# A change to a kernel

A Trainium2 kernel in raw Bass. Each change is traced through the code before it is run; then its result is given, and at the end why.

## The inputs

From the reference program:

~~~python
kernel_name = 'mk_cond_seq_d1_seqx_r2_4bd396'
~~~

The reference program's inputs, by name, type and shape:

~~~text
x: float32 [8, 1024, 512]
cond_1024: float32 [8, 512]
L0_cond_Wqkv: float32 [512, 1536]
L0_cond_Wproj: float32 [512, 512]
L0_cond_bproj: float32 [512]
L0_cond_W1: float32 [512, 2048]
L0_cond_b1: float32 [2048]
L0_cond_W2: float32 [2048, 512]
L0_cond_b2: float32 [512]
L0_cond_g1: float32 [512]
L0_cond_be1: float32 [512]
L0_cond_g2: float32 [512]
L0_cond_be2: float32 [512]
L0_cond_Wada: float32 [512, 3072]
L0_cond_bada: float32 [3072]
~~~

## The kernel

This version passes the check below. Parts that the changes do not touch are left out, as marked.

~~~python
from contextlib import ExitStack
import concourse.bass as bass
from concourse import mybir
ALU = mybir.AluOpType
ACT = mybir.ActivationFunctionType
AX_X = mybir.AxisListType.X
F32 = mybir.dt.float32
F32R = mybir.dt.float32r
BF16 = mybir.dt.bfloat16
P = 128
EPS = 1e-5
MASKED = -1e30
# ... lines 13 to 16 left out
NCH = 20
SLOTS = NCH // 2
BODY_STEPS = 2 * NCH
BODY_SLOTS = 2 * SLOTS
ERING = 8
SRING = 2
XB = 512
NXR = XB // P
AHEAD = 3
A_TURNS = 4
A_NQK, A_NV = 8, 4
A_ITEMS = A_NQK + A_NV
A_MM = 12
A_SHARES = ((6, 0, 6), (2, 8, 2), (6, 0, 6), (1, 5, 1, 5), (2, 8, 2), (5, 1, 5, 1)) * 2
A_STORE_LAG = 2
LATE_END, HIGH_LATE, LOW_LATE, STORE_LATE = 5, 2, 3, 4
Q, K = 0, 1
HIGH = (1, 0)
LOW = (0, 1)
QK_RING = 4
# ... lines 37 to 57 left out
INVERT_AT, INVERT_FIRST_AT = {5: (0,), 7: (1,), 14: (2,), 15: (3,)}, {6: (0,), 7: (1,), 14: (2,), 15: (3,)}
PROJECT_AT = (4, 5)
RESIDUAL_AT = (5, 6)
STATS_AT, RSTD_AT, NORM_AT, TURN2_AT, MODULATE2_AT, REST_AT = 7, 8, 9, {9: (0,), 10: (1,), 11: (2,), 12: (3,)}, 12, 15
ROWS_HI_AT, ROWS_LO_AT = 13, 14
TURN2_SECOND_AT, SOONER = {9: (0, 1), 10: (2,), 11: (3,)}, 1
FINISH_AT = OUT_LAG - 1
FIRST_LOAD_AT, FIRST_GATES_AT, FIRST_RELOAD_AT = 12, 20, 30
FIRST_PROJECT_AT, FIRST_RSTD_AT, FIRST_MODULATE_AT = (25, 26), 28, 37
FIRST_HIDDEN = 2
LAST_OUT = ((13, 0), (14, 0), (13, 1), (15, 0), (14, 1), (15, 1))
W2_SHIFT, W2_EARLY, W2_EARLY_AT = 4, 2, 36
PIECE_BODY = 13
PIECE_AT = {7: 0, 15: 1, 23: 2, 31: 3}
PIECE_LOW_LAG = 2
SMALL = sum(-(-n // 8) * 8 for n in (128, 64, 64, 32, 24, 8, 4, 4, 32, 64, 32, 128))
def score_chunks():
    out = []
    for quarter in reversed(range(4)):
        for kt in range(2 * quarter + 2):
            q0 = max(QUART * quarter, P * kt)
            out.append((quarter, kt, q0, QUART * (quarter + 1) - q0))
    return out
MAXES = (
    (((4, 0, 0, 512),), None),
    (((5, 0, 0, 512),), None),
    (((6, 0, 0, 512),), None),
    (((0, 0, 0, 128), (2, 0, 0, 384)), slice(0, 4, 3)),
    (((1, 0, 0, 256), (5, 1, 512, 256)), slice(1, 4, 2)),
    (((7, 1, 512, 512),), slice(3, 4)),
    (((3, 0, 0, 512),), slice(3, 4)),
    (((4, 1, 512, 128), (6, 1, 512, 384)), slice(0, 4, 3)),
    (((7, 0, 0, 512),), None),
)
NMX = len(MAXES)
MASKED_PIECES = [n for n, (_, diag) in enumerate(MAXES) if diag is not None]
def placed(chunks):
    return [(*chunk, sum(c[3] for c in chunks[:n])) for n, chunk in enumerate(chunks)]
CHUNKS = score_chunks()
# ... lines 97 to 103 stand in the diff
    groups = SUM_GROUPS[with_a]
    n = next(n for n, g in enumerate(groups) if i in g)
    last = groups[n - SRING][-1]
    return (h * len(groups) + n) % SRING, groups[n], last if n >= SRING else last - SLOTS
SUMS_END = {with_a: [g[-1] for g in groups] for with_a, groups in SUM_GROUPS.items()}
assert all({groups[-2][-1], groups[-1][-1]} <= set(DIAG_SLOTS) and groups[-1] == (9,) for groups in SUM_GROUPS.values())
LAST_SLOT = {CHUNKS[2 * i][0]: i for i in DIAG_SLOTS}
assert len(CHUNKS) == NCH and SLOTS % SRING == 0
assert sorted((qt, part) for chunks, _ in MAXES for qt, part, _, _ in chunks) == \
    [(qt, part) for qt in range(8) for part in range(1 + qt // 4)]
def item_at(s):
    for n, shares in enumerate(A_SHARES):
        if s < len(shares):
            return n, sum(shares[:s]), sum(shares[:s + 1])
        s -= len(shares)
    return None
def item_ended(s):
    at = item_at(s) if s >= 0 else None
    return at[0] if at and at[2] == A_MM and at[1] < A_MM else None
def mod_place(n, half):
    return (32 * (2 * n + half), 0, 0) if n < 2 else (32 * (n - 2), 1, 256 * half)
def wait(eng, sem, value):
    if isinstance(value, int) and value <= 0:
        return
    eng.wait_ge(sem, value)
def build(nc, x, cond, Wqkv, Wproj, bproj, W1, b1, W2, b2, g1, be1, g2, be2, Wada, bada, out):
    B, T, D = x.shape
    H, HD = 16, 32
    F = W1.shape[1]
    KT = D // P
    FT = F // P
    ROWS = B * T
    QK3 = 3 * D
    SCALE = float(HD) ** -0.5
    IPB = H // GH
    NIT = B * IPB
# ... lines 140 to 152 left out
    with ExitStack() as keep:
        sems = {}
        def sem(name):
            if name not in sems:
                sems[name] = keep.enter_context(nc.semaphore(name))
            return sems[name]
        def sb(stack, name, shape, dt=F32):
            return stack.enter_context(nc.sbuf_tensor(name, shape, dt))
        def sb_full_low(stack, name, shape):
            with nc.sbuf_tensor(name + "_full", shape, F32) as full:
                pass
            return full, sb(stack, name + "_l", shape, F32R)
# ... lines 165 to 177 left out
        qk_hl = sb(att, "qk_hl", [P, QK_RING, 2, XB])
        vout = sb(att, "vout", [P, V_RING, D])
        with nc.sbuf_tensor("wada", [P, 6, KT, D], F32) as wada:
# ... lines 181 to 253 left out
        qk_stored = [sem(f"qk_stored{s}") for s in range(QK_RING)]
        v_stored = [sem(f"v_stored{s}") for s in range(V_RING)]
        o_stored = [sem(f"o_stored{s}") for s in range(2)]
        A_NLO = A_NQK
# ... lines 258 to 267 left out
        def mod_turned(n, k):
            at = mod_place(n, k // 2)[0]
            return psS[:, at // 32, k * B:(k + 1) * B]
# ... lines 271 to 278 left out
        def normalised(ia):
            return xn_first if isinstance(ia, int) and ia <= AHEAD else xin[:]
        def modulated(ia, k):
            return normalised(ia).rearrange("p r (k c) -> p k r c", k=KT)[:, k]
        def ended(u, s, with_a, after_a):
            if s >= 0:
                return (u + AHEAD, item_ended(s)) if with_a and item_ended(s) is not None else None
            return (u - 1 + AHEAD, item_ended(s + BODY_STEPS)) if after_a and item_ended(s + BODY_STEPS) is not None \
                else None
        def formed(u, s, lag, late, with_a, after_a):
            if (s - late) % NCH == LATE_END:
                return ended(u, s - late, with_a, after_a)
            return ended(u, s - lag, with_a, after_a) if (s - lag) % NCH != LATE_END else None
        def item_bank(n, alone):
            return n % 2 if alone and n <= TURN_AFTER_ALONE[0] else 1
        def turn_bank(ia, k, alone):
            return 1 if not alone else 0 if ia > 0 else k % 2
        def key_cols(kt, par):
            c = P * kt + (T if kt < 2 and par else 0)
            return slice(c, c + P)
        block = keep.enter_context(nc.Block())
        @block.sync
        def _(sp):
            sp.dma_start(csb[:], cond).then_inc(sem("cond_loaded"), 16)
            for n in range(2):
                sp.dma_start(wada[:, n], wa_v[:, :, n * D:(n + 1) * D]).then_inc(sem(f"wada_loaded{n}"), 16)
            def load_x(ia, r):
                if r == 0:
                    if isinstance(ia, int) and ia <= AHEAD + 1:
                        wait(sp, sem("xn_ready"), ia)
                    else:
                        sp.wait_ge(sem("xm_lo"), ia * KT)
                    past(sp, "sp")
                sp.dma_start(xin[:, r], x_rows[bass.ds(ia * XB + r * P, P)]).then_inc(sem(f"x_loaded{r}"), 16)
            for r in range(NXR):
                load_x(0, r)
            for c in range(3):
                sp.dma_start(wqkv[:, :, c * D:(c + 1) * D], wq_v[:, :, c * D:(c + 1) * D])\
                  .then_inc(sem(f"wqkv_loaded{c}"), 16)
            for r in range(NXR):
                load_x(1, r)
            for n in range(2, 6):
                sp.dma_start(wada[:, n], wa_v[:, :, n * D:(n + 1) * D]).then_inc(sem(f"wada_loaded{n}"), 16)
            def store_gates():
                for n in (2, 5):
                    at, part, _ = mod_place(n, 0)
                    sp.wait_ge(sem("mod_ready"), n + 3)
                    past(sp, "sp")
                    sp.dma_start(mod_dram[n], mod[at:at + B, part]).then_inc(sem("mod_stored"), 16)
            def a_store(ia, n):
                sp.wait_ge(sem("a_lo_done"), ia * A_NLO + n + 1)
                past(sp, "sp")
                sp.dma_start(qk_dram[n % 2, n // 2, :, :, bass.ds(ia * XB, XB)],
                             qk_hl[:, n % QK_RING]).then_inc(qk_stored[n % QK_RING], 16)
            def o_store(u, it, n):
                i = u * 2 + it
                b, hg = i // IPB, i % IPB
                sp.wait_ge(sem("o_copied"), i * 4 + n + 1)
                past(sp, "sp")
                cols = bass.ds(b * T + QUART * (3 - n), QUART)
                sp.dma_start(o_dram[bass.ds(hg * P, P), cols], o_sb[:, n % 2, 0:QUART]).then_inc(o_stored[n % 2], 16)
                sp.dma_start(s_dram[bass.ds(hg * GH, GH), cols], o_sb[0:P:HD, n % 2, QUART:2 * QUART])\
                  .then_inc(o_stored[n % 2], 16)
            def load_rows(u, ahead, p, kind, tile, cols, done):
                b, hg = group(u, ahead)
                src = qk_dram[kind, hg].rearrange("(j c) s r -> j c s r", j=GH) if isinstance(u, int) else \
                    qk_dram[kind, bass.ds(hg, 1)].rearrange("a (j c) s r -> (a j) c s r", j=GH)
                src = src[:, :, :, bass.ds(b * T + QUART * p, QUART)]
                sp.dma_start(tile[0:2 * HD, :, cols].bitcast(F32), src.rearrange("j c s r -> (c s) j r"))\
                  .then_inc(done[p], 16)
                sp.dma_start(tile[2 * HD:3 * HD, :, cols].bitcast(F32),
                             src[:, :, HIGH[kind]].rearrange("j c r -> c j r")).then_inc(done[p], 16)
            def load_k(u, ahead, p):
                wait(sp, sem("scores_ready"),
                     u * (2 * BODY_STEPS) + (ahead - 1) * (2 * NCH) + (4 * (LAST_SLOT[p] + 1) if p else 0))
                past(sp, "sp")
                c = QUART * p if p or ahead % 2 == 0 else T
                load_rows(u, ahead, p, K, kst, slice(c, c + QUART), k_loaded)
            def load_q(u, ahead, p):
                wait(sp, sem("scores_ready"), u * (2 * BODY_STEPS) + (ahead - 1) * (2 * NCH) + 4 * (LAST_SLOT[p] + 1))
                past(sp, "sp")
                c = QUART * (p % 2)
                load_rows(u, ahead, p, Q, qst[:, p // 2], slice(c, c + QUART), q_loaded)
            def load_max(u, ahead):
                b, hg = group(u, ahead)
                if isinstance(u, int) and u == 0 and ahead < 2:
                    own = {2 * hg + kind: 2 + 1 for kind in (Q, K)}
                else:
                    own = dict.fromkeys(range(QK_RING), (b + 1) * (2 * A_NQK // QK_RING))
                for s, stores in own.items():
# ... lines 369 to 372 left out
                for tile, kind in ((kmx, K), (qmx, Q)):
                    src = qk_dram[kind, hg, :, HIGH[kind]] if isinstance(u, int) else \
                        qk_dram[kind, bass.ds(hg, 1), :, HIGH[kind]].rearrange("a p r -> (a p) r")
                    sp.dma_start(tile[:, ahead % 2, :].bitcast(F32), src[:, bass.ds(b * T, T)])\
                      .then_inc(max_loaded[ahead % 2], 16)
            def load_v(u, ahead):
# ... lines 379 to 382 left out
                wait(sp, sem("pv_done"), u * BODY_SLOTS + (ahead - 1) * SLOTS)
# ... lines 384 to 386 left out
            for n in range(A_NQK):
# ... lines 388 to 393 left out
            for n in range(A_NQK):
# ... lines 395 to 411 left out
            for n in range(2, A_NQK):
# ... lines 413 to 422 left out
            def load_gate(dst, m, u, done):
                b = u // IPB
                src = mod_dram[m, b] if isinstance(u, int) else \
# ... lines 426 to 435 left out
            def load_gate2(u, par):
                wait(sp, sem("y_added"), 2 * (u - 1) if not isinstance(u, int) or u > 0 else 0)
# ... lines 438 to 454 left out
            def load_first_gates():
                for n in range(QK_RING):
                    sp.wait_ge(qk_stored[n], NXB * A_NQK // QK_RING * 16)
# ... lines 458 to 464 left out
            def load_piece(u, q):
                n = (u - PIECE_BODY) * 4 + q
                sp.wait_ge(sem("a_formed"), NXB * A_ITEMS)
                if isinstance(u, int) and u == NU - 1:
# ... lines 469 to 474 left out
            def body(u, with_a, with_ln, after_a, pieces):
                last = isinstance(u, int) and u == NU - 1
                for s in range(BODY_STEPS):
# ... lines 478 to 492 left out
                    if r in O_STORE_AT:
                        back, n = O_STORE_AT[r]
                        if not (isinstance(u, int) and u == 0 and h < back):
                            o_store(u, h - back, n)
                    item = formed(u, s, A_STORE_LAG, STORE_LATE, with_a, after_a)
                    if item and item[1] < A_NQK:
                        a_store(*item)
# ... lines 500 to 519 left out
            sp.wait_ge(sem("pv_done"), NIT * SLOTS)
# ... lines 521 to 544 left out
        def _(pe):
# ... lines 546 to 551 left out
            def modulation(first, end):
# ... lines 553 to 556 left out
                for k in range(KT):
                    for n, half in jobs:
                        at, part, c = mod_place(n, half or 0)
                        cols = slice(0, D) if half is None else slice(256 * half, 256 * (half + 1))
                        w = cols.stop - cols.start
                        mm = pe.matmul(psT[at:at + B, part, c:c + w], sT[:, k, :], wada[:, n, k, cols],
                                       start=(k == 0), stop=(k == KT - 1), skip_group_check=True)
                mm.then_inc(sem("mod_formed"), 1)
            def mod_turn(shift, scale, ready):
                pe.wait_ge(sem("mod_ready"), ready)
                for n in (shift, scale):
                    for k in range(KT):
                        at, part, first = mod_place(n, k // 2)
                        mm = pe.transpose(mod_turned(n, k), mod[at:at + B, part, first + k % 2 * P:first + (k % 2 + 1) * P],
                                          ident[at:at + B, at:at + B])
# ... lines 572 to 574 left out
            def a_turn(ia, k, alone):
# ... lines 576 to 578 left out
                if not alone:
                    pe.wait_ge(sem("a_copied"), (ia - 1) * A_ITEMS + TURN_AFTER[k])
                elif ia > 0 and k == 0:
                    pe.wait_ge(sem("a_copied"), (ia - 1) * A_ITEMS + TURN_AFTER_ALONE[0])
# ... lines 583 to 589 left out
            def a_item(ia, n, first, end, alone, turns):
                bank = item_bank(n, alone)
                if first == 0:
# ... lines 593 to 596 left out
                    elif alone and n == 1:
                        pe.wait_ge(sem("a_copied"), ia * A_ITEMS)
                    elif alone and n <= TURN_AFTER_ALONE[0]:
                        pe.wait_ge(sem("a_copied"), ia * A_ITEMS + n - 1)
                    elif turns and n in TURN_AFTER:
                        pe.wait_ge(sem("a_modulated"), (ia + 1) * A_TURNS + TURN_AFTER.index(n) + 1)
                    else:
                        pe.wait_ge(sem("a_copied"), ia * A_ITEMS + n)
                for q in range(first, end):
# ... lines 606 to 609 left out
                    if n < A_NQK:
# ... lines 611 to 613 left out
                    else:
                        m = n - A_NQK
                        a, w = ((xm_h, wqkv_h), (xm_h, wqkv_l), (xm_l, wqkv_h))[q % 3]
                        mm = pe.matmul(psA[:, bank, :], a[:, k, m * P:(m + 1) * P], w[:, k, 2 * D:3 * D], **ends)
                    if n == A_ITEMS - 1 and q % 3 == 2 and k < KT - 1:
# ... lines 619 to 621 left out
            def max_item(u, ahead, n, masks):
# ... lines 623 to 634 left out
                if masks and diag is not None:
                    for h in range(GH):
                        at = psS[:, h].rearrange("p (j c) -> p j c", c=P)[:, diag]
                        mm = pe.matmul(at, ident_b[:], mask_b[:].to_broadcast([P, len(chunks) if diag.step else 1, P]),
# ... lines 639 to 661 left out
            def added_sums(u, t, with_a):
                h, i = divmod(t, SLOTS)
                place, slots, _ = sum_place(h, i, with_a)
                pe.wait_ge(sem("added"), (u * 2 + h) * SLOTS + i + 1)
# ... lines 666 to 671 left out
            def values(u, t):
                if t < 0:
                    u, t = u - 1, t + BODY_SLOTS
                h, i = divmod(t, SLOTS)
# ... lines 676 to 694 left out
            def diagonal_sums(u, t):
# ... lines 696 to 698 left out
                h, i = divmod(t, SLOTS)
                it = u * 2 + h
                if i in DIAG_SLOTS:
# ... lines 702 to 707 left out
                    pe.wait_ge(sem("added"), it * SLOTS + i + 1)
# ... lines 709 to 715 left out
            def project(u, par, r):
                if isinstance(u, int) and u == 0 and r == 0:
# ... lines 718 to 720 left out
                wait(pe, sem("gated"), NR * (u - 1) + r + 1 if not isinstance(u, int) or u > 0 else 0)
# ... lines 722 to 728 left out
            def body(u, with_a, with_ln):
                last = isinstance(u, int) and u == NU - 1
                for s in range(BODY_STEPS):
# ... lines 732 to 737 left out
                    sums = slot and s // 2 >= 2 and (s // 2 - 2) % SLOTS in [i for i in SUMS_END[with_a] if i not in DIAG_SLOTS]
# ... lines 739 to 747 left out
                    at = item_at(s) if with_a else None
                    late = s % 2 == 1 and at is not None and at[1] == 0
                    if at and not late:
                        a_item(u + AHEAD, *at, False, with_ln)
# ... lines 752 to 765 left out
                    if late:
                        a_item(u + AHEAD, *at, False, with_ln)
# ... lines 768 to 771 left out
            for ia in range(AHEAD):
                for n in range(A_ITEMS):
                    if ia == 0 and n < 2:
                        pe.wait_ge(sem("wqkv_lo"), n + 1)
                    if ia == 0 and n == A_NQK:
# ... lines 777 to 800 left out
            def hidden(u, par, m):
                if m == 0:
                    pe.wait_ge(sem("rows_lo"), u + 1)
                if isinstance(u, int) and u == 0 and m == 0:
                    pe.wait_ge(sem("exp_done"), NU * BODY_STEPS * 2)
                if isinstance(u, int) and u == 0 and m == 2:
# ... lines 807 to 815 left out
            def mlp_rows(u, m, r):
                if m == 0:
                    wait(pe, sem("gated2"), 2 * u - 1 + r if not isinstance(u, int) or u > 0 else 0)
# ... lines 819 to 823 left out
            def mlp_out(u, m):
                if isinstance(u, int) and u == 0 and m % 2 == 0:
# ... lines 826 to 830 left out
            def rows(u, par, prepare):
                for m in range(FT):
                    if not (isinstance(u, int) and u == 0 and m < FIRST_HIDDEN):
# ... lines 834 to 839 left out
                    elif not (isinstance(u, int) and u == 0):
# ... lines 841 to 852 left out
            for m, r in LAST_OUT:
                pe.wait_ge(sem("h_lo"), (NA - 1) * FT + m + 1)
                mm = mlp_rows(NA - 1, m, r)
                if m == FT - 1:
                    mm.then_inc(sem("last_done"), 1)
        @block.scalar
        def _(act):
            def load_bada(n, half):
                at, part, c = mod_place(n, half or 0)
                cols = slice(n * D, (n + 1) * D) if half is None else slice(n * D + 256 * half, n * D + 256 * (half + 1))
                act.dma_start(bada_sb[at:at + B, part, c:c + cols.stop - cols.start], bada[cols].partition_broadcast(B))\
                   .then_inc(sem(f"bada_loaded{part}"), 16)
            for n in range(2):
                for half in range(2):
                    load_bada(n, half)
            for n, v in enumerate((g1, be1, g2, be2)):
                act.dma_start(gb[:, n], v).then_inc(sem("small_loaded"), 16)
            act.wait_ge(sem("cond_turned"), 1)
            act.activation(silu[:, 0], psA[:, 0, 0:KT * B], ACT.Exp, scale=-1.0).then_inc(sem("cond_exp"), 1)
            act.dma_start(b1c[:], b1).then_inc(sem("small_loaded"), 16)
            for n in range(2, 6):
                load_bada(n, None)
            def a_modulate(ia, k, alone):
                b = ia // 2
                act.wait_ge(sem("a_turned"), ia * A_TURNS + k + 1)
                ca, cb = (coef[:, w, b, k:k + 1] if isinstance(ia, int) else
                          coef[:, w, bass.ds(b, 1), k] for w in (0, 1))
                act.activation(modulated(ia, k), psA[:, turn_bank(ia, k, alone), :].rearrange("p (r c) -> p r c", c=P),
                               ACT.Identity, scale=ca, bias=cb).then_inc(sem("a_modulated"), 1)
            def a_copy(ia, n, alone):
                if n < A_NQK:
                    wait(act, qk_stored[n % QK_RING], (ia * (A_NQK // QK_RING) + n // QK_RING) * 16)
                    dst, src = qk_hl[:, n % QK_RING, LOW[n % 2]], psA[:, item_bank(n, alone), :]
                else:
                    m = n - A_NQK
                    wait(act, v_stored[m % V_RING], (ia * (A_NV // V_RING) + m // V_RING) * 16)
# ... lines 889 to 894 stand in the diff
                if s % 2 == 0:
                    wait(act, sem("pv_done"), u * BODY_SLOTS + s // 2 - 2)
                    wait(act, sem("added"), u * BODY_SLOTS + s // 2 - 3)
                for hp in range(2):
                    act.wait_ge(sem("scores_ready"), (u * BODY_STEPS + s) * 2 + hp + 1)
                    act.activation(e[:, s % ERING, 2 * hp:2 * hp + 2, 0:w], score_bank(s, hp, with_a)[:, :, 0:w],
                                   ACT.Exp, scale=SCALE).then_inc(sem("exp_done"), 1)
            def o_copy(u, it, n):
                i = u * 2 + it
                wait(act, o_stored[n % 2], i * 64 + n // 2 * 32)
                act.wait_ge(sem("pv_done"), i * SLOTS + LAST_SLOT[3 - n] + 1)
                act.activation(o_sb[:, n % 2, :], psO, ACT.Copy).then_inc(sem("o_copied"), 1)
            def piece_high(u, q):
                n = (u - PIECE_BODY) * 4 + q
                act.wait_ge(sem(f"w1p_loaded{q}"), (u - PIECE_BODY + 1) * 16)
                act.activation(wa_h[:, bass.ds(n, 1)], wa[:, bass.ds(n, 1)], ACT.Copy)\
                   .then_inc(sem("w1p_hi"), 1)
            def v_store(ia, n):
                m = n - A_NQK
                act.wait_ge(sem("a_copied"), ia * A_ITEMS + n + 1)
                past(act, "act")
                act.dma_start(v_dram[bass.ds(ia * XB + m * P, P)], vout[:, m]).then_inc(v_stored[m], 16)
            def place_max(u, ahead, half):
                wait(act, sem("scores_ready"),
                     u * (2 * BODY_STEPS) + (ahead - 1) * (2 * NCH) + 4 * (LAST_SLOT[2 * half] + 1))
                act.wait_ge(sem("m_turned"), u * 2 + ahead + 1)
                past(act, "act")
                act.dma_start(qst[96:97, half].rearrange("a j q -> a (j q)").bitcast(F32),
                              m_row[16 * half:16 * half + 16, :].bitcast(F32)).then_inc(m_loaded[half], 16)
            def modulate2(u, par):
                b = u // IPB
                act.wait_ge(sem("turned2"), 4 * u + 4)
                for k in range(KT):
                    ca, cb = (coef[:, w, b, k:k + 1] if isinstance(u, int) else
                              coef[:, w, bass.ds(b, 1), k] for w in (2, 3))
                    a = act.activation(a_full[par][:, k, :], a_full[par][:, k, :], ACT.Identity, scale=ca, bias=cb)
                a.then_inc(sem("y2_done"), 1)
            def w2_high(n):
                if n == 0:
                    act.wait_ge(sem("pv_done"), NIT * SLOTS - 2)
                    act.wait_ge(sem("added"), NIT * SLOTS - 2)
                if n == W2_EARLY:
                    act.wait_ge(sem("added"), NIT * SLOTS)
                act.wait_ge(sem(f"w2_loaded{n}"), 16)
                act.activation(w2_piece(w2_h, n), w2_piece(w2_full, n), ACT.Copy).then_inc(sem("w2_hi"), 1)
            def body(u, with_a, with_ln, after_a, pieces):
                last = isinstance(u, int) and u == NU - 1
                for s in range(BODY_STEPS):
                    h, r = divmod(s, NCH)
                    if r in O_COPY_AT:
                        back, n = O_COPY_AT[r]
                        if not (isinstance(u, int) and u == 0 and h < back):
                            o_copy(u, h - back, n)
                    exps(u, s, with_a)
# ... lines 949 to 954 stand in the diff
                        a_copy(u + AHEAD, item_ended(s), False)
                    if with_ln and s in TURN_AT:
                        a_modulate(u + AHEAD + 1, TURN_AT.index(s), False)
                    if s in PIECE_AT and PIECE_AT[s] < pieces:
                        piece_high(u, PIECE_AT[s])
                    if last and s == FIRST_MODULATE_AT:
                        act.wait_ge(sem("small_loaded"), 5 * 16)
                        modulate2(0, 0)
            def wqkv_high(c):
# ... lines 964 to 973 stand in the diff
                a_modulate(0, k, True)
            for c in (1, 2):
                wqkv_high(c)
            for ia in range(AHEAD):
# ... lines 978 to 984 stand in the diff
                        a_modulate(ia + 1, TURN_AFTER_ALONE.index(n), True)
                    if (ia, n) == PLACE_ALONE_AT:
                        place_max(0, 0, 1)
                v_store(ia, A_ITEMS - 1)
            act.wait_ge(sem("masks_ready"), 1)
            act.activation(mask_b[:], mask_q[:, 0], ACT.Copy).then_inc(sem("products_ready"), 1)
            act.wait_ge(sem("ident_ready"), 1)
            act.activation(ident_b[:], ident[:], ACT.Copy).then_inc(sem("products_ready"), 1)
            body(0, True, True, False, 0)
            for u in range(1, NU - AHEAD - 1):
                body(u, True, True, True, 0)
            body(NU - AHEAD - 1, True, False, True, 0)
            body(NU - AHEAD, False, False, True, 4)
            body(NU - 2, False, False, False, 4)
            body(NU - 1, False, False, False, 2)
            o_copy(NU - 1, 1, 2)
            act.preload_act_table(ACT.Gelu)
            w2_high(0)
            o_copy(NU - 1, 1, 3)
            def gelu(u, m):
                wait(act, sem("mlp_done"), u * FT + m - 3)
                act.wait_ge(sem("hidden_ready"), u * FT + m + 1)
                act.activation(h_full[:, m % 4, :], psH[:, m % 4, 0:RA], ACT.Gelu, bias=b1c[:, m:m + 1])\
                   .then_inc(sem("gelu_done"), 1)
            def rows(u, par, prepare):
                for m in range(FT):
                    if isinstance(u, int) and u == 0 and m % 2 == 1 and m + 1 < FT:
                        w2_high((m + 1) // 2)
                    gelu(u, m)
                    if prepare and m == MODULATE2_AT - (SOONER if isinstance(u, int) and u == 0 else 0):
                        modulate2(u + 1, 1 - par)
            for par in range(2):
                rows(par, par, True)
            with act.Fori(1, NA // 2 - 1) as uu:
                for par in range(2):
# ... lines 1020 to 1023 left out
        def _(dve):
# ... lines 1025 to 1032 left out
            def wqkv_low(c):
                dve.wait_ge(sem("wqkv_hi"), c + 1)
                cols = slice(c * D, (c + 1) * D)
                dve.tensor_tensor(wqkv_l[:, :, cols], wqkv[:, :, cols], wqkv_h[:, :, cols].bitcast(F32),
                                  ALU.subtract).then_inc(sem("wqkv_lo"), 1)
            def modulation(part, w):
                dve.wait_ge(sem(f"bada_loaded{part}"), 4 * 16)
                dve.wait_ge(sem("mod_formed"), part + 1)
                for at in range(0, P, 32):
                    dve.tensor_tensor(mod[at:at + B, part, 0:w], psT[at:at + B, part, 0:w], bada_sb[at:at + B, part, 0:w],
# ... lines 1043 to 1052 left out
                       .then_inc(sem("coef_ready"), 1)
            def ln_stats(ia, r):
                dve.wait_ge(sem(f"x_loaded{r}"), 16 * (ia + 1))
                dve.bn_stats(stats[:, r], xin[:, r]).then_inc(sem("ln_stats"), 1)
            def ln_aggregate(ia):
                for r in range(NXR):
                    dve.wait_ge(sem("ln_stats"), ia * NXR + r + 1)
                    past(dve, "dve")
                    dve.bn_aggr(aggr[:, r], stats[:, r]).then_inc(sem("ln_aggr"), 1)
                dve.wait_ge(sem("ln_aggr"), ia * NXR + NXR)
                dve.tensor_scalar_add(veps[:], aggr[:, :, 1], EPS).then_inc(sem("ln_veps"), 1)
            def normalise(ia, r):
                dve.wait_ge(sem("ln_rstd"), ia + 1)
                if isinstance(ia, int) and 0 < ia <= AHEAD:
                    dve.wait_ge(sem("xm_lo"), ia * KT)
                a = dve.tensor_scalar(normalised(ia)[:, r], xin[:, r], aggr[:, r, 0:1], rstd[:, r:r + 1],
                                      ALU.subtract, ALU.mult)
                if r == NXR - 1:
                    a.then_inc(sem("xn_ready"), 1)
            def layer_norm(ia):
                for r in range(NXR):
                    ln_stats(ia, r)
                ln_aggregate(ia)
                if ia == 0:
                    modulation(0, 256)
                for r in range(NXR):
                    normalise(ia, r)
            def a_split(ia, k):
                dve.wait_ge(sem("a_modulated"), ia * A_TURNS + k + 1)
                if not (isinstance(ia, int) and ia == 0):
                    past(dve, "dve")
                    if k < KT - 1:
                        dve.wait_ge(sem("xm_freed"), (ia - 1) * (KT - 1) + k + 1)
                    else:
                        dve.wait_ge(sem("a_formed"), ia * A_ITEMS)
                high, low = (t[:, k].rearrange("p (r c) -> p r c", c=P) for t in (xm_h, xm_l))
# ... lines 1089 to 1100 stand in the diff
                if n == 0:
                    wait(dve, sem("max_joined"), i)
                dve.wait_ge(sem("max_formed"), i * NMX + n + 1)
                if masks and diag is not None:
                    at = psS[:].rearrange("p h (j c) -> p h j c", c=P)[:, :, diag]
                    dve.tensor_tensor(at, at, mask_q[:].to_broadcast([P, GH, len(chunks), P]), ALU.add)\
                       .then_inc(sem("max_masked"), 1)
                    dve.wait_ge(sem("max_masked"), i * len(MASKED_PIECES) + MASKED_PIECES.index(n) + 1)
                for qt, part, _, w, col in placed(chunks):
                    reduce = dve.tensor_reduce(mx[:, part, :, qt], psS[:, :, col:col + w], AX_X, ALU.max)
                reduce.then_inc(sem("max_reduced"), 1)
            def max_join(u, ahead):
                i = u * 2 + ahead
                dve.wait_ge(sem("max_reduced"), i * NMX + NMX)
                first, second = (mx[:, part].rearrange("p h (s t) -> p s h t", s=2) for part in range(2))
                dve.tensor_tensor(mxc[:], first, second, ALU.max).then_inc(sem("max_joined"), 1)
            def max_row(u, ahead):
                i = u * 2 + ahead
                for s in range(2):
                    wait(dve, m_loaded[s], i * 16)
                dve.wait_ge(sem("max_turned"), i + 1)
                dve.tensor_copy(m_row[:], psS[0:GH * KTN, 0, 0:P]).then_inc(sem("m_turned"), 1)
            def body(u, with_a, with_ln, after_a):
                last = isinstance(u, int) and u == NU - 1
                for s in range(BODY_STEPS):
                    h, r = divmod(s, NCH)
                    if r == JOIN_AT and not (last and h == 1):
                        max_join(u, h + 1)
                    if r == MAX_TURN_AT and not (last and h == 1):
                        max_row(u, h + 1)
                    if with_a and s == SPLIT_LAST_AT and not (isinstance(u, int) and u == 0):
                        a_split(u + AHEAD, KT - 1)
                    if with_ln and s in SPLIT_AT:
                        a_split(u + AHEAD + 1, SPLIT_AT[s])
                    if r in MAX_AT:
# ... lines 1136 to 1144 stand in the diff
                        ln_aggregate(u + AHEAD + 1)
                    if with_ln and s in LN_NORM_AT:
                        normalise(u + AHEAD + 1, LN_NORM_AT.index(s))
            layer_norm(0)
            dve.wait_ge(sem("small_loaded"), 5 * 16)
            coefficients(0, 0, 1)
            wqkv_low(0)
            for k in range(KT):
                a_split(0, k)
            wqkv_low(1)
            dve.wait_ge(sem("mx_set"), 1)
            dve.wait_ge(sem("masks_ready"), 1)
            for ia in range(AHEAD):
                for n in range(A_ITEMS):
                    if (ia, n) in MAX_ALONE_AT:
                        max_item(0, *MAX_ALONE_AT[ia, n], True)
                    if (ia, n) == TURN_ALONE_AT:
                        max_join(0, 0)
                        max_row(0, 0)
                    if n == 3 and ia < AHEAD - 1:
                        layer_norm(ia + 1)
                    if (ia, n) == (0, MOD_FORM_AT + 1):
                        modulation(1, D)
                    if (ia, n) == (1, 0):
                        coefficients(1, 3, 4)
                    if (ia, n) == (AHEAD - 1, 2):
                        for r in range(NXR):
                            ln_stats(AHEAD, r)
                        ln_aggregate(AHEAD)
                    if (ia, n) == (AHEAD - 1, 4):
                        for r in range(NXR):
                            normalise(AHEAD, r)
                    if n == A_ITEMS - 1:
                        for k in range(KT - 1):
                            a_split(ia + 1, k)
                a_split(ia + 1, KT - 1)
# ... lines 1181 to 1190 left out
            def attended(u, par):
                dve.wait_ge(sem("sums_inverted"), KT * (u + 1))
                wait(dve, sem("hidden_ready"), (u - 1) * FT if not isinstance(u, int) or u > 1 else 0)
                dve.tensor_tensor(a_full[par][:], oin[:, 0], oin[:, 1], ALU.mult)\
                   .then_inc(sem("att_ready"), 1)
            def attended_split(u, par):
# ... lines 1197 to 1199 left out
                dve.tensor_tensor(a_l[par][:], a_full[par][:], a_h[par][:].bitcast(F32), ALU.subtract)\
# ... lines 1201 to 1208 left out
            def residual(u, par, r):
# ... lines 1210 to 1213 left out
                if r == 0:
                    dve.wait_ge(sem("xc_based"), u + 1)
                    wait(dve, sem(f"out_stored{par}"), (u // 2) * 16 if isinstance(u, int) else u * 8 - 8 * par)
# ... lines 1217 to 1228 left out
            def norm(u, par):
                dve.wait_ge(sem("ln2_rstd"), u + 1)
                for r in range(NR):
                    a = dve.tensor_scalar(xc[:, r], x1[par][:, r], aggr2[:, r, 0:1], rstd2[:, r:r + 1],
                                          ALU.subtract, ALU.mult)
# ... lines 1234 to 1251 left out
            def rows_low(u, par):
                dve.wait_ge(sem("rows_hi"), u + 1)
                dve.tensor_tensor(a_l[par][:], a_full[par][:], a_h[par][:].bitcast(F32), ALU.subtract)\
# ... lines 1255 to 1276 left out
            def prepare_step(u, par, m):
                second = isinstance(u, int) and u == 1
# ... lines 1279 to 1301 left out
            def rows(u, par, prepare, inverts):
                for m in range(FT):
                    hidden_high(u, m)
                    if m == FINISH_AT and not (isinstance(u, int) and u == 0):
                        finish(u - 1, 1 - par)
                    if isinstance(u, int) and u == 0 and m == 0:
# ... lines 1308 to 1311 left out
                    at = INVERT_FIRST_AT if isinstance(u, int) and u == 0 else INVERT_AT
                    for k in at.get(m, ()) if inverts else ():
# ... lines 1314 to 1330 left out
        def _(pool):
# ... lines 1332 to 1344 left out
            def low(dst, full, high):
                return pool.tensor_tensor(dst, full, high.bitcast(F32), ALU.subtract)
# ... lines 1347 to 1349 left out
            def a_low(ia, n):
                if n < A_NQK:
                    pool.wait_ge(sem("qk_hi"), ia * A_NQK + n + 1)
                    at = qk_hl[:, n % QK_RING, LOW[n % 2]]
                    pool.tensor_tensor(at.bitcast(F32R), at, qk_hl[:, n % QK_RING, HIGH[n % 2]],
                                       ALU.subtract).then_inc(sem("a_lo_done"), 1)
            def mask(u, s):
                if s % NCH in DIAG:
                    pool.wait_ge(sem("exp_done"), (u * BODY_STEPS + s) * 2 + 2)
                    past(pool, "pool")
                    at = e[:, s % ERING, :, 0:P]
                    pool.affine_select(out=at, in_=at, compare_op=ALU.is_ge, fill=0.0, base=0,
                                       pattern=[[0, GH], [1, P]], channel_multiplier=-1).then_inc(sem("masked"), 1)
            def half_add(u, t, with_a):
                h, i = divmod(t, SLOTS)
# ... lines 1365 to 1371 left out
                    pool.tensor_tensor(es[:, place], es[:, place], e[:, 2 * t % ERING], ALU.add)\
                        .then_inc(sem("half_added"), 1)
            def add(u, t, with_a):
                h, i = divmod(t, SLOTS)
                place, slots, last = sum_place(h, i, with_a)
                first, second, to = e[:, 2 * t % ERING], e[:, (2 * t + 1) % ERING], es[:, place]
                if i in DIAG_SLOTS:
                    pool.wait_ge(sem("masked"), (u * 2 + h) * len(DIAG) + 2 * DIAG_SLOTS.index(i) + 2)
                    first, second, to = first[:, :, P:QUART], second[:, :, 0:P], to[:, :, 0:P]
                else:
                    pool.wait_ge(sem("exp_done"), (u * BODY_STEPS + 2 * t + 2) * 2)
                if i != slots[0]:
                    pool.wait_ge(sem("half_added"), (u * 2 + h) * HALF_ADDS + HALF_ADDED.index(i) + 1)
                    if i in DIAG_SLOTS:
                        to = es[:, place, :, P:QUART]
                    pool.tensor_tensor(to, to, second, ALU.add).then_inc(sem("added"), 1)
                    return
                if last % SLOTS in DIAG_SLOTS:
                    wait(pool, sem("pv_done"), u * BODY_SLOTS + h * SLOTS + last + 1)
                else:
                    wait(pool, sem("summed"), (u * 2 + h) * len(OTHER_SLOTS) + OTHER_SLOTS.index(last) + 1)
                past(pool, "pool")
                pool.tensor_tensor(to, first, second, ALU.add).then_inc(sem("added"), 1)
            def piece_low(u, q, part):
                n = (u - PIECE_BODY) * 4 + q
                cols = slice(part * 512, (part + 1) * 512)
                pool.wait_ge(sem("w1p_hi"), n + 1)
                low(wa_l[:, bass.ds(n, 1), cols], wa[:, bass.ds(n, 1), cols], wa_h[:, bass.ds(n, 1), cols])\
                    .then_inc(sem("w1p_lo"), 1)
            def rstd_2(u):
                pool.wait_ge(sem("ln2_veps"), u + 1)
                pool.tensor_tensor(rstd2[:], veps2[:], power[:, 0:NR], ALU.pow).then_inc(sem("ln2_rstd"), 1)
            def body(u, with_a, with_ln, after_a, pieces):
                for s in range(BODY_STEPS):
                    mask(u, s)
                    if s % 2 == 0:
# ... lines 1408 to 1416 stand in the diff
                        rstd_2(0)
                    for part in range(2):
                        q = PIECE_AT.get(s - PIECE_LOW_LAG - 2 * part)
                        if q is not None and q < pieces:
                            piece_low(u, q, part)
            a_rstd(0)
            pool.wait_ge(sem("wqkv_hi"), 3)
            for k in range(KT):
                low(wqkv_l[:, k, 2 * D:3 * D], wqkv[:, k, 2 * D:3 * D], wqkv_h[:, k, 2 * D:3 * D])\
                    .then_inc(sem("wqkv_lo_pool"), 1)
            for ia in range(AHEAD):
                for n in range(A_ITEMS):
                    if n == 3:
                        a_rstd(ia + 1)
                    a_low(ia, n)
            pool.wait_ge(sem("xm_lo"), (AHEAD + 1) * KT)
            past(pool, "pool")
            body(0, True, True, False, 0)
            with pool.Fori(1, NU - AHEAD - 1) as u:
                body(u, True, True, True, 0)
            body(NU - AHEAD - 1, True, False, True, 0)
            body(NU - AHEAD, False, False, True, 4)
            body(NU - 2, False, False, False, 4)
            body(NU - 1, False, False, False, 2)
            def w2_low(n):
                pool.wait_ge(sem("w2_hi"), n + 1)
                low(w2_piece(w2_l, n), w2_piece(w2_full, n), w2_piece(w2_h, n)).then_inc(sem("w2_lo"), 1)
            def hidden_low(u, m):
                pool.wait_ge(sem("h_hi"), u * FT + m + 1)
                low(h_l[:, m % 4, :], h_full[:, m % 4, :], h_h[:, m % 4, :]).then_inc(sem("h_lo"), 1)
            def rows(u, prepare):
                for m in range(FT):
                    hidden_low(u, m)
                    if isinstance(u, int) and u == 0 and m % 2 == 1 and m + 1 < FT:
                        w2_low((m + 1) // 2)
# ... lines 1452 to 1483 left out
~~~

## The check

Each version is built for the chip and then run in the instruction-level simulator with its race detector on. The run must end, and the outputs must be finite and agree with the reference within bounds. A version can fail by a data race, a semaphore race, a deadlock, NaN or inf, wrong values, a read of memory that it has not written, or a refusal by the build. The simulator fills memory that was never written with NaN and refuses most reads of bytes that still belong to an earlier tile.

## Change 1, to the kernel above

~~~diff
--- before.py
+++ after.py
@@ -97,7 +97,7 @@
 DIAG = [c for c, (_, kt, q0, _) in enumerate(CHUNKS) if q0 == P * kt]
 DIAG_SLOTS = [i for i in range(SLOTS) if 2 * i in DIAG]
 OTHER_SLOTS = [i for i in range(SLOTS) if i not in DIAG_SLOTS]
-SUM_GROUPS = {True: [(0, 1, 2), (3,), (4, 5)] + [(i,) for i in range(6, SLOTS)], False: [(i,) for i in range(SLOTS)]}
+SUM_GROUPS = {True: [(0, 1, 2, 3), (4, 5, 6), (7, 8), (9,)], False: [(i,) for i in range(SLOTS)]}
 HALF_ADDED = [i for g in SUM_GROUPS[True] for i in g[1:]]
 HALF_ADDS = len(HALF_ADDED)
 def sum_place(h, i, with_a):
@@ -889,6 +889,10 @@
                     dst, src = vout[:, m % V_RING], psA[:, item_bank(n, alone), :]
                 act.wait_ge(sem("a_formed"), ia * A_ITEMS + n + 1)
                 act.activation(dst, src, ACT.Copy).then_inc(sem("a_copied"), 1)
+            def a_high(ia, n):
+                act.wait_ge(sem("a_copied"), ia * A_ITEMS + n + 1)
+                act.activation(qk_hl[:, n % QK_RING, HIGH[n % 2]].bitcast(F32R), qk_hl[:, n % QK_RING, LOW[n % 2]],
+                               ACT.Copy).then_inc(sem("qk_hi"), 1)
             def exps(u, s, with_a):
                 c = s % NCH
                 w = CHUNKS[c][3]
@@ -949,6 +953,9 @@
                     item = ended(u, s - 1, with_a, after_a)
                     if item and item[1] >= A_NQK:
                         v_store(*item)
+                    item = formed(u, s, 1, HIGH_LATE, with_a, after_a)
+                    if item and item[1] < A_NQK:
+                        a_high(*item)
                     if r in PLACE_AT and not (last and h + PLACE_AT[r][0] == 2):
                         place_max(u, h + PLACE_AT[r][0], PLACE_AT[r][1])
                     if with_a and item_ended(s) is not None:
@@ -964,10 +971,6 @@
                 act.wait_ge(sem(f"wqkv_loaded{c}"), 16)
                 cols = slice(c * D, (c + 1) * D)
                 act.activation(wqkv_h[:, :, cols], wqkv[:, :, cols], ACT.Copy).then_inc(sem("wqkv_hi"), 1)
-            def a_high_alone(ia, n):
-                act.wait_ge(sem("a_copied"), ia * A_ITEMS + n + 1)
-                act.activation(qk_hl[:, n % QK_RING, HIGH[n % 2]].bitcast(F32R), qk_hl[:, n % QK_RING, LOW[n % 2]],
-                               ACT.Copy).then_inc(sem("qk_hi"), 1)
             wqkv_high(0)
             act.wait_ge(sem("coef_ready"), KT)
             for k in range(A_TURNS):
@@ -978,7 +981,7 @@
                 for n in range(A_ITEMS):
                     a_copy(ia, n, True)
                     if n < A_NQK:
-                        a_high_alone(ia, n)
+                        a_high(ia, n)
                     if n > A_NQK:
                         v_store(ia, n - 1)
                     if n in TURN_AFTER_ALONE:
@@ -1089,12 +1092,12 @@
                 dve.tensor_copy(high, modulated(ia, k)).then_inc(sem("xm_hi"), 1)
                 dve.wait_ge(sem("xm_hi"), ia * KT + k + 1)
                 dve.tensor_tensor(low, modulated(ia, k), high.bitcast(F32), ALU.subtract).then_inc(sem("xm_lo"), 1)
-            def a_high(ia, n):
+            def a_low(ia, n):
                 if n < A_NQK:
-                    dve.wait_ge(sem("a_copied"), ia * A_ITEMS + n + 1)
-                    full = qk_hl[:, n % QK_RING, LOW[n % 2]]
-                    dve.tensor_tensor(qk_hl[:, n % QK_RING, HIGH[n % 2]].bitcast(F32R), full, full, ALU.max)\
-                       .then_inc(sem("qk_hi"), 1)
+                    dve.wait_ge(sem("qk_hi"), ia * A_NQK + n + 1)
+                    at = qk_hl[:, n % QK_RING, LOW[n % 2]]
+                    dve.tensor_tensor(at.bitcast(F32R), at, qk_hl[:, n % QK_RING, HIGH[n % 2]],
+                                      ALU.subtract).then_inc(sem("a_lo_done"), 1)
             def max_item(u, ahead, n, masks):
                 i = u * 2 + ahead
                 chunks, diag = MAXES[n]
@@ -1136,9 +1139,9 @@
                         d, n = MAX_AT[r]
                         if not (last and h + d >= 2):
                             max_item(u, h + d, n, with_a)
-                    item = formed(u, s, 1, HIGH_LATE, with_a, after_a)
+                    item = formed(u, s, 1, LOW_LATE, with_a, after_a)
                     if item:
-                        a_high(*item)
+                        a_low(*item)
                     if with_ln and s in LN_STATS_AT:
                         ln_stats(u + AHEAD + 1, LN_STATS_AT.index(s))
                     if with_ln and s == LN_AGGR_AT:
@@ -1408,9 +1411,6 @@
                         half_add(u, s // 2, with_a)
                     else:
                         add(u, s // 2, with_a)
-                    item = formed(u, s, 1, LOW_LATE, with_a, after_a)
-                    if item:
-                        a_low(*item)
                     if with_ln and s == LN_AGGR_AT:
                         a_rstd(u + AHEAD + 1)
                     if isinstance(u, int) and u == NU - 1 and s == FIRST_RSTD_AT:
~~~

### Trace

1. Hunks in order.
 - `SUM_GROUPS[True]` becomes `(0,1,2,3),(4,5,6),(7,8),(9,)`. It touches `es` places and the counts of `half_added`, `added`, `summed` and `pv_done`.
 - ACT gains a general `a_high`: it reads LOW and writes HIGH of `qk_hl`, waits on `a_copied` and increments `qk_hi`.
 - ACT `body` calls `a_high` at `formed(u, s, 1, HIGH_LATE, ...)`.
 - `a_high_alone` is removed and its prologue call renamed.
 - DVE `a_high` is replaced by `a_low`: it waits on `qk_hi` and increments `a_lo_done`.
 - DVE `body` calls `a_low` at LOW_LATE.
 - Pool `body` loses `a_low`; the Pool prologue keeps it.

2. Import-time asserts. `score_chunks()` gives quarter 3 chunks 0-7, quarter 2 chunks 8-13, quarter 1 chunks 14-17 and quarter 0 chunks 18-19. DIAG is 6,7,12,13,16,17,18,19, so DIAG_SLOTS is 3,6,8,9 and OTHER_SLOTS is 0,1,2,4,5,7. The last two group ends are 8 and 9, both diagonal, and the last group is `(9,)`. The assert holds. Each group stays within one quarter: slots 0-3, 4-6, 7-8 and 9.

3. Ring places. There are four groups, so `(h * 4 + n) % 2` is n % 2. Group 0 reuses the place of group 2 of the previous h, ending at 8: `last - SLOTS` = -2, and -2 % 10 = 8, diagonal. Group 1 follows slot 9. Group 2 follows slot 3, and group 3 follows slot 6. At the switch to bodies without A, slot 0 takes place 0 after slot 8 (place 0), and slot 1 takes place 1 after slot 9 (place 1). The places agree.

4. Does `add` give the right sum when a group ends on a diagonal slot? Slot 3: chunk 6 has q0 = 768 and width 256, chunk 7 has q0 = 896 and width 128. The half add puts all 256 columns of chunk 6 on `es`. Then `to = es[:, place, :, P:QUART]` takes `second[:, :, 0:P]`. Columns 896 to 1023 are the right ones. For group `(9,)` the old short form runs. HALF_ADDED is 1,2,3,5,6,8 and HALF_ADDS is 6, and the waits use the same index.

5. Does the half add of a diagonal slot read chunk 6 before its mask? `mask(u, s)` stands before `half_add` at the same even s, but Pool program order is no barrier between its cores. Masking and addition use the same partitions here; the waits inside `half_add` are in the omitted part. Open, with no printed line against it.

6. PE side. SUMS_END[True] is 3,6,8,9, so the filtered `sums` list is empty and `diagonal_sums` has to consume every group. Its body is omitted. `summed` is waited on in bodies without A at `(u * 2 + h) * 6 + index + 1`, an absolute count, so the earlier bodies must have raised it for the other slots too. In the old grouping an added sum closed slots 2, 5 and 7. Who raises `summed` for a group with a diagonal end is not printed. The dead branch in `add` for diagonal members shows the code was shaped for such groups, but that is no proof.

7. ACT `a_high` bytes. `a_copy` at the end step s waits on `qk_stored` for the slot, then writes LOW. `a_high` one step later waits `a_copied >= ia * A_ITEMS + n + 1`, so the copy has landed. HIGH was last read by the same store `a_copy` waited for. ACTIVATE Copy from SBUF to an F32R view is the form used in the prologue. Legal.

8. DVE `a_low` bytes. It waits `qk_hi >= ia * 8 + n + 1`, so ACT has read LOW and written HIGH. It overwrites LOW in place at equal positions. The store waits on `a_lo_done`. The V items are excluded by `n < A_NQK`. Both inputs are whole-partition SBUF operands of one tile.

9. Could the ACT-DVE step tie deadlock? Item 0 of ia 3 has shares (6,0,6) and ends at s = 2. ACT copies at 2, and highs at 3 after `exps(3)`. DVE lows at 3, and SP stores at 4. In ACT step 3 the printed waits of `exps` are `scores_ready`, with `pv_done` and `added` only on even s; none names a DVE event after that low. An item ending at s % 20 = 5 has high at 7, low at 8 and store at 9. `place_max`, which waits on `m_turned`, comes after `a_high`. DVE's `max_row` precedes `a_low` in its step and waits on `m_loaded` of an older group. No cycle is seen in the printed lines. Pool's `body` no longer waits on `qk_hi`, so `added` gets freer.

10. Counts. `qk_hi` is now raised by ACT alone, 8 per block. `a_lo_done` reaches 24 from Pool in the prologue, then DVE raises 25 and on.

11. Can DVE's first increment meet SP's wait for 22, 23 or 24? DVE needs `qk_hi` 25, which needs `a_copy(3, 0)`, which waits `qk_stored[0] >= 96`. That is the store of (2,4), thus `a_lo_done` 21. DVE's own `ln_rstd >= 4` proves only Pool lows through (2,2). So printed waits do not directly order Pool's lows (2,5) to (2,7) before DVE's first. An order can still come through SP, if a load that PE steps 0 to 3 or `ln_stats` uses is issued after the store of (2,7). Those SP lines are omitted. This is the sharpest risk and stays possible rather than shown.

12. Tail of A. After the last with_a body, `after_a` carries items ended near step 39 into the next body. ACT, DVE and SP all use `formed` with the same `after_a`.

13. Weighing. Values, places, operands and the qk ring close on printed lines. Three points rest on omitted lines: the `a_lo_done` handover, the `summed` count and the mask before the half add. The handover would be a semaphore race and would be met first. The riskiest new access is DVE's in-place low over LOW; `dve.wait_ge(sem("qk_hi"), ia * A_NQK + n + 1)` closes it. With nothing proven to fail, a pass is forecast by a narrow margin.

Verdict before the run: it passes the check (chance of passing: 56 in 100).

### Result

The version failed with a semaphore race.

~~~text
SemaphoreRace: DVE (I-23607) increments semaphore 140:a_lo_done from 24 to 25 and is not ordered after SP (I-203)'s wait for it >= 22, which can be met by Pool (I-25158) (incremented it to 22) and also by this update: on hardware the wait may pass after either.
~~~

## Trying a fix

Step 11 found it: DVE's update of `a_lo_done` from 24 to 25 is ordered neither after SP's wait for 22 nor after Pool's increment to 22. The first DVE low must wait until Pool's 24 have landed; that also covers 23 and 24.

~~~diff
--- before.py
+++ after.py
@@ -1095,4 +1095,6 @@
             def a_low(ia, n):
                 if n < A_NQK:
+                    if isinstance(ia, int) and ia == AHEAD and n == 0:
+                        dve.wait_ge(sem("a_lo_done"), AHEAD * A_NQK)
                     dve.wait_ge(sem("qk_hi"), ia * A_NQK + n + 1)
                     at = qk_hl[:, n % QK_RING, LOW[n % 2]]
~~~

At (3, 0) DVE now waits for all 24 Pool increments, so every DVE update follows those that SP's waits count. No deadlock: `a_split(3, KT - 1)` waits for `a_formed` 36, which needs `a_copied` 35, after `qk_hi` 24; Pool's lows then need nothing from DVE. Left open are the `summed` counts of groups that end on diagonal slots, which rest on omitted PE lines and may now show. Chance of passing: 72 in 100.

The patched version passed the check.

The run confirms the handover: DVE's update from 24 to 25 now follows Pool's 24 increments; the patched version was not run on a chip. The patch cures the fault and keeps DVE's first low from overlapping Pool's last prologue lows. Waiting for the store of (2, 7), `qk_stored[3]` at 96, would probably serve too, since SP issues that store after its wait for 24. "needs `a_copied` 35" guesses at the unprinted `TURN_AFTER_ALONE`; 34 would serve too.

## Why change 1 failed

By the checker's rule, an increment that a wait did not count is safe when ordered after that wait or after the increments it counted. Before the change Pool made them all, in item order.

A chip could store wrong values. Engines run in parallel unless semaphores order them, as the Trainium skill's architecture overview says. SP could store (2, 5) before its low part is written. That needs Pool to lag far behind, and was not run.

The trace in hindsight. Step 11 found the exact pair, with the right 96, 21 and 22, and wrote that "printed waits do not directly order Pool's lows (2,5) to (2,7) before DVE's first". Step 13 then let a possible rescue by omitted SP loads outweigh it: "With nothing proven to fail, a pass is forecast". The missing order was assumed without a line that supplied it. The printed evidence included `exps`, whose `added` wait at s = 2 is not positive, so ACT does not wait there for Pool.

Step 10's "then DVE raises 25 and on" states an order that no printed line gives; step 11 questioned it.

Steps 5 and 6 left the mask before `half_add` and the `summed` count open. The patched version has the same lines for both, and the check found no fault there; those lines stay partly unprinted.

To carry over. When a change moves part of a semaphore's increments to another engine, take the new engine's first increment and trace which of the old waits are certainly over by then, or whether the increments that they count have certainly landed. A chain through a ring slot covers the in-order waits only up to the store that it waits for, so later stores, here on other slots, need their own order or a separate semaphore.
